# Ordering the start of each layer's feed-forward matmuls after the paired layernorm stage, in a hand-synchronised six-layer attention and FFN kernel

A Trainium2 kernel in raw Bass, reviewed for correctness before it was run.

## The reference

~~~python
import numpy as np
import jax
import jax.numpy as jnp
def _softmax(x, axis=-1):
    return jax.nn.softmax(x, axis=axis)
def _gelu(x):
    return jax.nn.gelu(x, approximate=True)
def _silu(x):
    return jax.nn.silu(x)
def _sigmoid(x):
    return jax.nn.sigmoid(x)
def _layernorm(x, axis=-1, eps=1e-05):
    m = jnp.mean(x, axis=axis, keepdims=True)
    v = jnp.var(x, axis=axis, keepdims=True)
    return (x - m) / jnp.sqrt(v + eps)
def _scatter_add(tgt, idx, src, axis=0):
    return tgt.at[idx].add(src)
def _segment_sum(src, seg, n):
    return jax.ops.segment_sum(src, seg, n)
kernel_name = 'mk_adaln_ffn_d1_seqx_r8_2c72b3'
def setup_inputs(seed: int=0):
    np.random.seed(seed)
    _w = jnp.asarray
    def _rec_inputs():
        import jax
        import jax.numpy as jnp
        _rk = jax.random.key(seed)
        x = 7.22e-05 + 1 * jax.random.normal(jax.random.fold_in(_rk, 1), (32, 128, 128), jnp.float32)
        _lenS = 128 - jax.random.randint(jax.random.fold_in(_rk, 7), (32,), 0, max(1, 128 // 4) + 1, jnp.int32)
        _lenS2 = 128 - jax.random.randint(jax.random.fold_in(_rk, 8), (32,), 0, max(1, 128 // 4) + 1, jnp.int32)
        fside_BxSxS_0 = 4.13588e-05 + 0.999923 * jax.random.normal(jax.random.fold_in(_rk, 11), (32, 128, 128), jnp.float32)
        itok_B_18_1004 = jax.random.randint(jax.random.fold_in(_rk, 12), (32,), 18, 1005, jnp.int32)
        return (x, fside_BxSxS_0, itok_B_18_1004)
    x, fside_BxSxS_0, itok_B_18_1004 = _rec_inputs()
    def _L0_cond_setup():
        import jax, jax.numpy as jnp
        import numpy as np
        B, L1, L2, DIN, DOUT, H = (8, 128, 128, 128, 128, 16)
        DH = DOUT // H
        SCALE = 1.0 / np.sqrt(DH).astype(np.float32)
        key = jax.random.key(seed)
        ks = jax.random.split(key, 13)
        s = 0.02
        return {'seq1': jax.random.normal(ks[0], (B, L1, DIN), jnp.float32), 'seq2': jax.random.normal(ks[1], (B, L2, DIN), jnp.float32), 'seq_len1': jax.random.randint(ks[2], (B,), 1, L1 + 1, jnp.int32), 'Wq': jax.random.normal(ks[3], (DIN, DOUT), jnp.float32) * s, 'bq': jnp.zeros((DOUT,), jnp.float32), 'Wk': jax.random.normal(ks[4], (DIN, DOUT), jnp.float32) * s, 'bk': jnp.zeros((DOUT,), jnp.float32), 'Wv': jax.random.normal(ks[5], (DIN, DOUT), jnp.float32) * s, 'bv': jnp.zeros((DOUT,), jnp.float32), 'Wo': jax.random.normal(ks[6], (DOUT, DOUT), jnp.float32) * s, 'bo': jnp.zeros((DOUT,), jnp.float32), 'b_prev': jax.random.normal(ks[7], (1, 1, DIN), jnp.float32) * s, 'b_self': jax.random.normal(ks[8], (1, 1, DIN), jnp.float32) * s}
    _L0_cond_all = _L0_cond_setup()
    _L0_cond_in = {k: v for k, v in _L0_cond_all.items() if k in ('Wq', 'bq', 'Wk', 'bk', 'Wv', 'bv', 'Wo', 'bo', 'b_prev', 'b_self')}
    del _L0_cond_all
    def _L0_ffn_setup():
        import jax, jax.numpy as jnp
        import numpy as np
        DIM = 128
        DEPTH = 6
        HEADS = 16
        DIM_HEAD = 64
        WINDOW = 32
        INNER = HEADS * DIM_HEAD
        DIM_INNER = int(DIM * 4 * 2 / 3)
        QK_SCALE = 8.0
        def shift_tokens(t):
            a, s = jnp.split(t, 2, -1)
            s = jnp.pad(s, ((0, 0), (1, 0), (0, 0)))[:, :-1]
            return jnp.concatenate([a, s], -1)
        def l2norm(t):
            return t / jnp.maximum(jnp.linalg.norm(t, axis=-1, keepdims=True), 1e-12)
        def rotate_half(x):
            x1, x2 = jnp.split(x, 2, -1)
            return jnp.concatenate([-x2, x1], -1)
        def rotary_tables(n):
            half = jnp.arange(0, DIM_HEAD, 2, dtype=jnp.float32)
            inv_freq = 1.0 / 10000.0 ** (half / DIM_HEAD)
            t = jnp.arange(n, dtype=jnp.float32)
            freqs = t[:, None] * inv_freq[None, :]
            freqs = jnp.concatenate([freqs, freqs], -1)
            base_scale = (half + 0.4 * DIM_HEAD) / (1.4 * DIM_HEAD)
            power = (t - n // 2) / (WINDOW // 2)
            scale = base_scale[None, :] ** power[:, None]
            scale = jnp.concatenate([scale, scale], -1)
            return (freqs, scale)
        def local_attention(q, k, v):
            b, h, n, d = q.shape
            w = WINDOW
            nw = n // w
            bq = q.reshape(b, h, nw, w, d)
            bk = k.reshape(b, h, nw, w, d)
            bv = v.reshape(b, h, nw, w, d)
            def look(t):
                p = jnp.pad(t, ((0, 0), (0, 0), (1, 0), (0, 0), (0, 0)))
                return jnp.concatenate([p[:, :, :nw], p[:, :, 1:]], axis=3)
            bk2, bv2 = (look(bk), look(bv))
            seq = jnp.arange(n).reshape(nw, w)
            seq_p = jnp.pad(seq, ((1, 0), (0, 0)), constant_values=-1)
            jt = jnp.concatenate([seq_p[:nw], seq_p[1:]], axis=1)
            it = seq[:, :, None]
            jb = jt[:, None, :]
            mask = (it < jb) | (it > jb + w) | (jb == -1)
            sim = jnp.einsum('bhwie,bhwje->bhwij', bq, bk2) * QK_SCALE
            sim = jnp.where(mask, -jnp.finfo(sim.dtype).max, sim)
            attn = jax.nn.softmax(sim, -1)
            out = jnp.einsum('bhwij,bhwje->bhwie', attn, bv2)
            return out.reshape(b, h, n, d)
        def attn_layer(x, Wqkv, qs, ksc, Wo):
            b, n, _ = x.shape
            qkv = x @ Wqkv
            q, k, v = jnp.split(qkv, 3, -1)
            sh = lambda t: t.reshape(b, n, HEADS, DIM_HEAD).transpose(0, 2, 1, 3)
            q, k, v = (sh(q), sh(k), sh(v))
            q = l2norm(q) * qs
            k = l2norm(k) * ksc
            freqs, scale = rotary_tables(n)
            cos, sin = (jnp.cos(freqs), jnp.sin(freqs))
            q = q * cos * scale + rotate_half(q) * sin * scale
            inv = 1.0 / scale
            k = k * cos * inv + rotate_half(k) * sin * inv
            out = local_attention(q, k, v)
            out = out.transpose(0, 2, 1, 3).reshape(b, n, INNER)
            return out @ Wo
        def ffn_layer(x, g, bln, W1, b1, W2, b2):
            mu = x.mean(-1, keepdims=True)
            var = ((x - mu) ** 2).mean(-1, keepdims=True)
            xn = (x - mu) / jnp.sqrt(var + 1e-05) * g + bln
            hg = xn @ W1 + b1
            a, gate = jnp.split(hg, 2, -1)
            return a * jax.nn.gelu(gate, approximate=False) @ W2 + b2
        key = jax.random.key(seed)
        ks = jax.random.split(key, 8)
        B, N = (2, 256)
        init = lambda k, shape: jax.random.normal(k, shape, jnp.float32) * 0.02
        return {'x': jax.random.normal(ks[0], (B, N, DIM), jnp.float32), 'Wqkv': init(ks[1], (DEPTH, DIM, 3 * INNER)), 'q_scale': jnp.ones((DEPTH, DIM_HEAD), jnp.float32), 'k_scale': jnp.ones((DEPTH, DIM_HEAD), jnp.float32), 'Wo': init(ks[2], (DEPTH, INNER, DIM)), 'ln_g': jnp.ones((DEPTH, DIM), jnp.float32), 'ln_b': jnp.zeros((DEPTH, DIM), jnp.float32), 'W1': init(ks[3], (DEPTH, DIM, 2 * DIM_INNER)), 'b1': jnp.zeros((DEPTH, 2 * DIM_INNER), jnp.float32), 'W2': init(ks[4], (DEPTH, DIM_INNER, DIM)), 'b2': jnp.zeros((DEPTH, DIM), jnp.float32)}
    _L0_ffn_all = _L0_ffn_setup()
    _L0_ffn_in = {k: v for k, v in _L0_ffn_all.items() if k in ('Wqkv', 'q_scale', 'k_scale', 'Wo', 'ln_g', 'ln_b', 'W1', 'b1', 'W2', 'b2')}
    del _L0_ffn_all
    return {'x': x, 'fside_BxSxS_0': fside_BxSxS_0, 'itok_B_18_1004': itok_B_18_1004, 'L0_cond_Wq': _L0_cond_in['Wq'], 'L0_cond_bq': _L0_cond_in['bq'], 'L0_cond_Wk': _L0_cond_in['Wk'], 'L0_cond_bk': _L0_cond_in['bk'], 'L0_cond_Wv': _L0_cond_in['Wv'], 'L0_cond_bv': _L0_cond_in['bv'], 'L0_cond_Wo': _L0_cond_in['Wo'], 'L0_cond_bo': _L0_cond_in['bo'], 'L0_cond_b_prev': _L0_cond_in['b_prev'], 'L0_cond_b_self': _L0_cond_in['b_self'], 'L0_ffn_Wqkv': _L0_ffn_in['Wqkv'], 'L0_ffn_q_scale': _L0_ffn_in['q_scale'], 'L0_ffn_k_scale': _L0_ffn_in['k_scale'], 'L0_ffn_Wo': _L0_ffn_in['Wo'], 'L0_ffn_ln_g': _L0_ffn_in['ln_g'], 'L0_ffn_ln_b': _L0_ffn_in['ln_b'], 'L0_ffn_W1': _L0_ffn_in['W1'], 'L0_ffn_b1': _L0_ffn_in['b1'], 'L0_ffn_W2': _L0_ffn_in['W2'], 'L0_ffn_b2': _L0_ffn_in['b2']}
def reference(x, fside_BxSxS_0, itok_B_18_1004, L0_cond_Wq, L0_cond_bq, L0_cond_Wk, L0_cond_bk, L0_cond_Wv, L0_cond_bv, L0_cond_Wo, L0_cond_bo, L0_cond_b_prev, L0_cond_b_self, L0_ffn_Wqkv, L0_ffn_q_scale, L0_ffn_k_scale, L0_ffn_Wo, L0_ffn_ln_g, L0_ffn_ln_b, L0_ffn_W1, L0_ffn_b1, L0_ffn_W2, L0_ffn_b2):
    import jax
    import jax.numpy as jnp
    def _L0_cond_ref(seq1, seq2, seq_len1, Wq, bq, Wk, bk, Wv, bv, Wo, bo, b_prev, b_self):
        import jax, jax.numpy as jnp
        import numpy as np
        B, L1, L2, DIN, DOUT, H = (8, 128, 128, 128, 128, 16)
        DH = DOUT // H
        SCALE = 1.0 / np.sqrt(DH).astype(np.float32)
        b, l1, _ = seq1.shape
        l2 = seq2.shape[1]
        query = seq2 + b_self
        key = jnp.concatenate([seq1 + b_prev, seq2 + b_self], 1)
        value = jnp.concatenate([seq1, seq2], 1)
        q = (query @ Wq + bq).reshape(b, l2, H, DH).transpose(0, 2, 1, 3)
        k = (key @ Wk + bk).reshape(b, l1 + l2, H, DH).transpose(0, 2, 1, 3)
        v = (value @ Wv + bv).reshape(b, l1 + l2, H, DH).transpose(0, 2, 1, 3)
        score_prev = jnp.einsum('bhqd,bhkd->bhqk', q, k[:, :, :l1]) * SCALE
        score_self = (q * k[:, :, l1:]).sum(-1, keepdims=True) * SCALE
        mask = jnp.arange(l1)[None, :] < seq_len1[:, None]
        score_prev = jnp.where(mask[:, None, None, :], score_prev, -jnp.inf)
        score = jnp.concatenate([score_prev, score_self], -1)
        weights = jax.nn.softmax(score, axis=-1)
        attn = jnp.einsum('bhqk,bhkd->bhqd', weights[..., :-1], v[:, :, :l1])
        attn = attn + weights[..., -1:] * v[:, :, l1:]
        attn = attn.transpose(0, 2, 1, 3).reshape(b, l2, H * DH)
        return attn @ Wo + bo
    def _L0_ffn_ref(x, Wqkv, q_scale, k_scale, Wo, ln_g, ln_b, W1, b1, W2, b2):
        import jax, jax.numpy as jnp
        import numpy as np
        DIM = 128
        DEPTH = 6
        HEADS = 16
        DIM_HEAD = 64
        WINDOW = 32
        INNER = HEADS * DIM_HEAD
        DIM_INNER = int(DIM * 4 * 2 / 3)
        QK_SCALE = 8.0
        def shift_tokens(t):
            a, s = jnp.split(t, 2, -1)
            s = jnp.pad(s, ((0, 0), (1, 0), (0, 0)))[:, :-1]
            return jnp.concatenate([a, s], -1)
        def l2norm(t):
            return t / jnp.maximum(jnp.linalg.norm(t, axis=-1, keepdims=True), 1e-12)
        def rotate_half(x):
            x1, x2 = jnp.split(x, 2, -1)
            return jnp.concatenate([-x2, x1], -1)
        def rotary_tables(n):
            half = jnp.arange(0, DIM_HEAD, 2, dtype=jnp.float32)
            inv_freq = 1.0 / 10000.0 ** (half / DIM_HEAD)
            t = jnp.arange(n, dtype=jnp.float32)
            freqs = t[:, None] * inv_freq[None, :]
            freqs = jnp.concatenate([freqs, freqs], -1)
            base_scale = (half + 0.4 * DIM_HEAD) / (1.4 * DIM_HEAD)
            power = (t - n // 2) / (WINDOW // 2)
            scale = base_scale[None, :] ** power[:, None]
            scale = jnp.concatenate([scale, scale], -1)
            return (freqs, scale)
        def local_attention(q, k, v):
            b, h, n, d = q.shape
            w = WINDOW
            nw = n // w
            bq = q.reshape(b, h, nw, w, d)
            bk = k.reshape(b, h, nw, w, d)
            bv = v.reshape(b, h, nw, w, d)
            def look(t):
                p = jnp.pad(t, ((0, 0), (0, 0), (1, 0), (0, 0), (0, 0)))
                return jnp.concatenate([p[:, :, :nw], p[:, :, 1:]], axis=3)
            bk2, bv2 = (look(bk), look(bv))
            seq = jnp.arange(n).reshape(nw, w)
            seq_p = jnp.pad(seq, ((1, 0), (0, 0)), constant_values=-1)
            jt = jnp.concatenate([seq_p[:nw], seq_p[1:]], axis=1)
            it = seq[:, :, None]
            jb = jt[:, None, :]
            mask = (it < jb) | (it > jb + w) | (jb == -1)
            sim = jnp.einsum('bhwie,bhwje->bhwij', bq, bk2) * QK_SCALE
            sim = jnp.where(mask, -jnp.finfo(sim.dtype).max, sim)
            attn = jax.nn.softmax(sim, -1)
            out = jnp.einsum('bhwij,bhwje->bhwie', attn, bv2)
            return out.reshape(b, h, n, d)
        def attn_layer(x, Wqkv, qs, ksc, Wo):
            b, n, _ = x.shape
            qkv = x @ Wqkv
            q, k, v = jnp.split(qkv, 3, -1)
            sh = lambda t: t.reshape(b, n, HEADS, DIM_HEAD).transpose(0, 2, 1, 3)
            q, k, v = (sh(q), sh(k), sh(v))
            q = l2norm(q) * qs
            k = l2norm(k) * ksc
            freqs, scale = rotary_tables(n)
            cos, sin = (jnp.cos(freqs), jnp.sin(freqs))
            q = q * cos * scale + rotate_half(q) * sin * scale
            inv = 1.0 / scale
            k = k * cos * inv + rotate_half(k) * sin * inv
            out = local_attention(q, k, v)
            out = out.transpose(0, 2, 1, 3).reshape(b, n, INNER)
            return out @ Wo
        def ffn_layer(x, g, bln, W1, b1, W2, b2):
            mu = x.mean(-1, keepdims=True)
            var = ((x - mu) ** 2).mean(-1, keepdims=True)
            xn = (x - mu) / jnp.sqrt(var + 1e-05) * g + bln
            hg = xn @ W1 + b1
            a, gate = jnp.split(hg, 2, -1)
            return a * jax.nn.gelu(gate, approximate=False) @ W2 + b2
        for i in range(DEPTH):
            x = attn_layer(shift_tokens(x), Wqkv[i], q_scale[i], k_scale[i], Wo[i]) + x
            x = ffn_layer(shift_tokens(x), ln_g[i], ln_b[i], W1[i], b1[i], W2[i], b2[i]) + x
        return x
    x = x + _L0_ffn_ref(_L0_cond_ref(x, fside_BxSxS_0, itok_B_18_1004, L0_cond_Wq, L0_cond_bq, L0_cond_Wk, L0_cond_bk, L0_cond_Wv, L0_cond_bv, L0_cond_Wo, L0_cond_bo, L0_cond_b_prev, L0_cond_b_self), L0_ffn_Wqkv, L0_ffn_q_scale, L0_ffn_k_scale, L0_ffn_Wo, L0_ffn_ln_g, L0_ffn_ln_b, L0_ffn_W1, L0_ffn_b1, L0_ffn_W2, L0_ffn_b2)
    return x
_drawn_inputs = setup_inputs
def setup_inputs(seed=0):
    import zlib
    import numpy as np
    out = dict(_drawn_inputs(seed))
    spreads = {'L0_cond_bq': (0.0, 0.8),
     'L0_cond_bk': (0.0, 0.8),
     'L0_cond_bv': (0.0, 0.327),
     'L0_cond_bo': (0.0, 0.1),
     'L0_ffn_q_scale': (1.0, 0.6),
     'L0_ffn_k_scale': (1.0, 0.6),
     'L0_ffn_ln_g': (1.0, 0.6),
     'L0_ffn_ln_b': (0.0, 0.8),
     'L0_ffn_b1': (0.0, 0.46),
     'L0_ffn_b2': (0.0, 0.1)}
    factors = {'fside_BxSxS_0': 8.0,
     'L0_cond_Wq': 8.0,
     'L0_cond_Wk': 8.0,
     'L0_cond_Wv': 8.0,
     'L0_cond_b_prev': 8.0,
     'L0_cond_b_self': 8.0}
    for name, (base, spread) in spreads.items():
        noise = np.random.default_rng([zlib.crc32(name.encode()), seed]).standard_normal(out[name].shape)
        drawn = base * np.exp(spread * noise) if base else spread * noise
        out[name] = jnp.asarray(drawn.astype(out[name].dtype))
    for name, factor in factors.items():
        out[name] = (out[name] * factor).astype(out[name].dtype)
    return out
~~~

## The kernel before

This version failed with a data race:

~~~text
PsumBankConflict: PSUM bank conflict (core 0): PE WRITE(bank2) and the earlier Activation READ(bank2) both use PSUM bank 2, partitions 0-31, and nothing orders them: the earlier instruction is Activation instruction #1589 and engine PE is only synchronized with Activation instructions through #1588. Two engines may not access one 2048-byte PSUM bank within the same 32-partition quadrant at the same time, reads included and whether or not their bytes overlap (here partitions 0-127 on Activation and 0-127 on PE): the bank is one single-ported RAM per partition and the hardware does not arbitrate. On trn2 the NEFF runs to completion and NRT reports TRAINIUM_NC_ERROR_TYPE_PSUM_COLLISION (NRT_EXEC_COMPLETED_WITH_ERR, code 1004), a colliding read can return corrupted data and a colliding Activation or DVE write is mostly dropped; measured for every pairing of a PE write, an Activation read or write and a DVE read or write in one block, clean across quadrants and across banks. Order the two with a semaphore wait, or put them on different banks. (neuron-cc's scheduler fences such pairs, in a pass concourse does not run; Tile serializes the accesses to each PSUM bank.)
Prior Instruction I-1541 : ACT Activation wait:S[var_done]>=R[Activation_tmp_1532] out=[dt.float32@lv_set:[[1024, 128], [1, 512]]] in=[dt.float32@bank2_set:[[512, 128], [1, 512]], dt.float32@eps_set:[[1, 128], [1, 1]], 1, 0] func=ActivationFunctionType.Ln  update:S[lv_done]++1
[cut]
~~~

Parts that the change does not touch are left out, as marked.

~~~python
from contextlib import ExitStack
import concourse.bass as bass
from concourse import mybir
F32 = mybir.dt.float32
BF16 = mybir.dt.bfloat16
I32 = mybir.dt.int32
ALU = mybir.AluOpType
ACT = mybir.ActivationFunctionType
AX = mybir.AxisListType
NEG = -1.0e30
EXP_LN = "natural_log_exp_and_others"
def build(nc, t):
    B, N, D = t["x"].shape
    L = t["Wqkv"].shape[0]
    DH = t["q_scale"].shape[1]
    INNER = t["Wo"].shape[1]
    H = INNER // DH
    HC = 16
    DC = D // HC
    FI = t["W2"].shape[1]
    FCH = [(c, min(128, FI - c)) for c in range(0, FI, 128)]
    GB = 4
    NG = B // GB
    HG = 4
    assert D == 128 and N == 128 and H == 16 and DH == 64 and len(FCH) == 3
    with ExitStack() as ctx:
        def sb(name, shape, dt=F32):
            return ctx.enter_context(nc.sbuf_tensor(name, shape, dt))
        def sem(name):
            return ctx.enter_context(nc.semaphore(name))
# ... lines 31 to 69 left out
        xg = sb("xg", [128, 2, 512])
        xn = sb("xn", [128, NG, 512])
        gate = sb("gate", [128, 3, 512])
        hid = sb("hid", [128, 3, 512])
# ... lines 74 to 99 left out
        bank = [ctx.enter_context(nc.psum_tensor(f"bank{i}", [128, 512], F32)) for i in range(8)]
        PJ = bank[0:2]
        TR = bank[2:4]
        SC = bank[4:6]
        PT = bank[6]
        OB = bank[7]
# ... lines 106 to 144 left out
        xg_done = sem("xg_done")
        xn_done = sem("xn_done")
        up_done = sem("up_done")
        gate_done = sem("gate_done")
# ... lines 149 to 188 left out
        def _(sp):
# ... lines 190 to 217 left out
            with sp.Fori(1, L) as l:
                sp.wait_ge(resid_done, l * B)
                load_attn(l)
                sp.wait_ge(ffn_done, l * NG)
                load_ffn(l)
            sp.wait_ge(ffn_done, L * NG)
            sp.dma_start(xall[:, :, :], t["x"].rearrange("b t d -> t b d")).then_inc(y_load, 16)
            with sp.Fori(0, NG) as k:
                sp.wait_ge(y_done, k + 1)
                sp.dma_start(t["out"][bass.ds(k * GB, GB), :, :].rearrange("b t d -> t b d"), xall[:, bass.ds(k * GB, GB), :]).then_inc(y_store, 16)
            sp.wait_ge(y_store, NG * 16)
        @block.tensor
        def _(pe):
            def mm(out, lhsT, rhs, start=True, stop=True, group=True):
                return nc.tensor.matmul(out, lhsT, rhs, start=start, stop=stop, skip_group_check=not group)
            def c_transpose(n, first):
                pe.wait_ge(ld_xin, n * 32 + 32)
                if not first:
                    pe.wait_ge(c_sT, n)
                nc.tensor.transpose(PJ[0][:, 0:128], xin[:, 0, :], ident[:, :])
                nc.tensor.transpose(PJ[0][:, 128:256], xin[:, 1, :], ident[:, :]).then_inc(c_tx, 1)
            def c_project(n, first):
                pe.wait_ge(c_sbT, n + 1)
                if not first:
                    pe.wait_ge(c_qke, n * 2)
                mm(PJ[1][:, 0:128], cw[:, 0, :], sbT[:, 1, :])
                mm(PJ[1][:, 128:384], cw[:, 1, :], sbT[:, :, :].rearrange("p a b -> p (a b)")).then_inc(c_qk, 1)
                if not first:
                    pe.wait_ge(c_ve, n * 2)
                mm(TR[0][:, 0:128], sT[:, 0, :], cw[:, 2, :])
                mm(TR[0][:, 128:256], sT[:, 1, :], cw[:, 2, :]).then_inc(c_vp, 1)
            def c_self_scores(n, first):
                pe.wait_ge(c_prod, n + 1)
                if not first:
                    pe.wait_ge(c_out, n)
                mm(TR[1][:, 0:HC], qk_self[:, :], hsel[:, :]).then_inc(c_self, 1)
            def c_scores(m, g, first):
                if g == 0:
                    pe.wait_ge(c_mrow, m + 1)
                    pe.wait_ge(c_km, m + 1)
                if g >= 2 or not first:
                    pe.wait_ge(c_prob, m * 4 + g - 1)
                mm(SC[g % 2][:, :], ones_row[:, :], mrow[:, :, :].rearrange("p a b -> p (a b)"), stop=True, group=False)
                mm(SC[g % 2][:, :], cq[:, :], km[:, 4 * g:4 * g + 4, :].rearrange("p a b -> p (a b)"), start=False, group=False).then_inc(c_sc, 1)
            def c_probT(m, g, first):
                pe.wait_ge(c_prob, m * 4 + g + 1)
                if g or not first:
                    pe.wait_ge(c_pt, m * 4 + g)
                for k in range(HG):
                    last = nc.tensor.transpose(PT[:, k * 128:(k + 1) * 128], prob[:, g % 2, k, :], ident[:, :])
                last.then_inc(c_ptp, 1)
            def c_av_(m, g, first):
                pe.wait_ge(c_pt, m * 4 + g + 1)
                if g == 0:
                    pe.wait_ge(c_ve, m * 2 + 2)
                    if not first:
                        pe.wait_ge(c_tail, m * 3)
                for k in range(HG):
                    h = HG * g + k
                    last = mm(OB[:, 9 * h:9 * h + 9], probT[:, g % 2, k, :], cv[:, h, :])
                last.then_inc(c_av, 1)
            def c_output(m):
                pe.wait_ge(c_att, m + 1)
                nc.tensor.transpose(TR[1][:, 128:256], att[:, :, :].rearrange("p a b -> p (a b)"), ident[:, :]).then_inc(c_ta, 1)
                pe.wait_ge(c_attT, m + 1)
                mm(TR[1][:, 256:384], cw[:, 3, :], attT[:, :]).then_inc(c_wo, 1)
            def c_iteration(n, m, first):
                if n is not None:
                    c_transpose(n, m is None)
                if m is not None:
                    c_scores(m, 0, first)
                    c_scores(m, 1, first)
                if n is not None:
                    c_project(n, m is None)
                if m is not None:
                    c_probT(m, 0, first)
                    c_scores(m, 2, first)
                    c_probT(m, 1, first)
                    c_av_(m, 0, first)
                    c_scores(m, 3, first)
                    c_av_(m, 1, first)
                    c_probT(m, 2, first)
                    c_av_(m, 2, first)
                    c_probT(m, 3, first)
                    c_av_(m, 3, first)
                    c_output(m)
                if n is not None:
                    c_self_scores(n, m is None)
            pe.wait_ge(ld_const, 80)
            pe.wait_ge(ld_cond, 176)
            pe.wait_ge(const_dve, 8)
            c_iteration(0, None, True)
            c_iteration(1, 0, True)
            with pe.Fori(2, B) as n:
                c_iteration(n, n - 1, False)
            c_iteration(None, B - 1, False)
            def project(it, c, first):
                if c == 0:
                    pe.wait_ge(xs_done, it * 2 + 2)
                if c >= 2:
                    pe.wait_ge(rot_done, it * 4 + c - 1)
                elif not first:
                    pe.wait_ge(v_done, it * 2 - 1 + c)
                mm(PJ[c % 2][:, :], xs[:, :], wqkv[:, 512 * c:512 * c + 512]).then_inc(proj_done, 1)
            def transpose_qk(jt, i, first):
                c = (i % 2) * 2 + i // 2
                pe.wait_ge(qk_done, jt * 4 + c + 1)
                if i >= 2:
                    pe.wait_ge(qkT_done, jt * 4 + i - 1)
                elif not first:
                    pe.wait_ge(resid_done, jt) if i == 0 else pe.wait_ge(oT_done, jt * 2)
                for k in range(4):
                    last = nc.tensor.transpose(TR[i % 2][:, k * 128:(k + 1) * 128], uv[:, c, 0, k * 128:(k + 1) * 128], ident[:, :])
                last.then_inc(qkT_psum, 1)
            def scores(jt, g, first):
                pe.wait_ge(qkT_done, jt * 4 + 2 + 2 * (g // 2))
                if g >= 2 or not first:
                    pe.wait_ge(prob_done, jt * 4 + g - 1)
                mm(SC[g % 2][:, :], identb[:, :], maskb[:, :, :].rearrange("p a b -> p (a b)"), stop=True, group=False)
                for k, h in enumerate(heads(g)):
                    r = slice(64 * (h % 2), 64 * (h % 2) + 64)
                    last = mm(SC[g % 2][:, k * 128:(k + 1) * 128], qT[r, h // 2, :], kT[r, h // 2, :],
                              start=False, stop=True, group=False)
                last.then_inc(score_done, 1)
            def transpose_prob(jt, g, first):
                pe.wait_ge(prob_done, jt * 4 + g + 1)
                if g or not first:
                    pe.wait_ge(probT_done, jt * 4 + g)
                for k in range(HG):
                    last = nc.tensor.transpose(PT[:, k * 128:(k + 1) * 128], prob[:, g % 2, k, :], ident[:, :])
                last.then_inc(probT_psum, 1)
            def times_v(jt, g, first):
                pe.wait_ge(probT_done, jt * 4 + g + 1)
                if g == 0:
                    pe.wait_ge(v_done, jt * 2 + 2)
                if g or not first:
                    pe.wait_ge(o_done, jt * 4 + g)
                for k, h in enumerate(heads(g)):
                    last = mm(OB[:, 65 * k:65 * k + 65], probT[:, g % 2, k, :], v[:, h, :])
                last.then_inc(av_done, 1)
            def transpose_o(jt, i):
                pe.wait_ge(o_done, jt * 4 + 2 * i + 2)
                pe.wait_ge(qkT_done, jt * 4 + 3 + i)
                for k in range(4):
                    c = 4 * i + k
                    last = nc.tensor.transpose(TR[i][:, k * 128:(k + 1) * 128],
                                               o[:, 2 * c:2 * c + 2, :].rearrange("p a b -> p (a b)"), ident[:, :])
                last.then_inc(oT_psum, 1)
            def out_project(jt):
                pe.wait_ge(oT_done, jt * 2 + 2)
                for c in range(8):
                    last = mm(TR[0][:, 0:128], wo[:, c, :], oT[:, c, :], start=c == 0, stop=c == 7)
                last.then_inc(wo_done, 1)
            def attention(it, jt, first):
                P, S = it is not None, jt is not None
                if S:
                    transpose_qk(jt, 0, first)
                    transpose_qk(jt, 1, first)
                if P:
                    project(it, 0, not S)
                if S:
                    scores(jt, 0, first)
                    transpose_qk(jt, 2, first)
                    scores(jt, 1, first)
                    transpose_qk(jt, 3, first)
                if P:
                    project(it, 1, not S)
                if S:
                    transpose_prob(jt, 0, first)
                    scores(jt, 2, first)
                if P:
                    project(it, 2, not S)
                if S:
                    times_v(jt, 0, first)
                    transpose_prob(jt, 1, first)
                    scores(jt, 3, first)
                if P:
                    project(it, 3, not S)
                if S:
                    times_v(jt, 1, first)
                    transpose_o(jt, 0)
                    transpose_prob(jt, 2, first)
                if P:
                    project(it, 4, not S)
                if S:
                    times_v(jt, 2, first)
                    transpose_prob(jt, 3, first)
                if P:
                    project(it, 5, not S)
                if S:
                    times_v(jt, 3, first)
                    transpose_o(jt, 1)
                    out_project(jt)
            def norm_pair(kt, first):
                for p in range(2):
                    pe.wait_ge(sx_done, (kt + p) * 2 + 2)
                    if not first:
                        pe.wait_ge(xc_done, kt - 1 + p)
                    mm(PJ[p][:, :], mean_w[:, :], sx[:, p, :, :].rearrange("p a b -> p (a b)")).then_inc(mean_done, 1)
                for p in range(2):
                    pe.wait_ge(xq_done, kt + p + 1)
                    if not first:
                        pe.wait_ge(lv_done, kt - 1 + p)
                    mm(TR[p][:, :], mean_w[:, :], xq[:, p, :]).then_inc(var_done, 1)
            def ffn_group(k, kt, first):
                pe.wait_ge(xn_done, kt + 1)
                for j, (c0, w) in enumerate(FCH):
                    if not first:
                        pe.wait_ge(hid_done, kt * 3 - 2 + j)
                    x_in = xn[:, bass.ds(k, 1), :].rearrange("p a b -> p (a b)")
                    mm(bank[2 * j][0:w, :], w1[:, FI + c0:FI + c0 + w], x_in).then_inc(up_done, 1)
                    mm(bank[2 * j + 1][0:w, :], w1[:, c0:c0 + w], x_in).then_inc(up_done, 1)
                if not first:
                    pe.wait_ge(ffn_done, kt)
                for j, (c0, w) in enumerate(FCH):
                    pe.wait_ge(hid_done, kt * 3 + 1 + j)
                    last = mm(bank[6][:, :], w2[0:w, j, :], hid[0:w, j, :], start=j == 0, stop=j == 2)
                last.then_inc(down_done, 1)
            with pe.Fori(0, L) as l:
                pe.wait_ge(ld_attn, l * 64 + 64)
                attention(l * B, None, True)
                attention(l * B + 1, l * B, True)
                with pe.Fori(2, B) as n:
                    it = pe.snap(l * B + n)
                    attention(it, it - 1, False)
                attention(None, l * B + (B - 1), False)
                pe.wait_ge(ld_ffn, l * 64 + 64)
                norm_pair(l * NG, True)
                with pe.Fori(1, NG // 2) as k:
                    norm_pair(l * NG + k * 2, False)
                ffn_group(0, l * NG, True)
                with pe.Fori(1, NG) as k:
                    ffn_group(k, l * NG + k, False)
            def result(k, p, first):
                pe.wait_ge(y_copy, k + 1)
                if not first:
                    pe.wait_ge(y_done, k - 1)
                for i in range(GB):
                    last = nc.tensor.transpose(PJ[p][:, i * 128:(i + 1) * 128], sx[:, p, i, :], ident[:, :])
                last.then_inc(y_psum, 1)
            result(0, 0, True)
            result(1, 1, True)
            with pe.Fori(1, NG // 2) as k:
                result(k * 2, 0, False)
                result(k * 2 + 1, 1, False)
        @block.scalar
        def _(act):
            nc.scalar.preload_act_table_set(EXP_LN)
            def c_values(n, first):
                act.wait_ge(c_vp, n + 1)
                if not first:
                    act.wait_ge(c_av, n * 4)
                    act.wait_ge(c_tail, n * 3)
                nc.scalar.copy(cv[:, :, 0:DC], TR[0][:, 0:128].rearrange("p (a b) -> p a b", a=HC)).then_inc(c_ve, 1)
                nc.scalar.copy(cvs[:, :, :].rearrange("p a b -> p (a b)"), TR[0][:, 128:256]).then_inc(c_ve, 1)
            def c_exp(m, g, first):
                act.wait_ge(c_max, m * 4 + g + 1)
                if g >= 2 or not first:
                    act.wait_ge(c_ptp, m * 4 + g - 1)
                for k in range(HG):
                    h = HG * g + k
                    last = nc.scalar.activation(prob[:, g % 2, k, :], SC[g % 2][:, k * 128:(k + 1) * 128], ACT.Exp,
                                                bias=cnm[:, h:h + 1])
                last.then_inc(c_prob, 1)
            def c_exp_self(m):
                act.wait_ge(c_ds, m + 1)
                nc.scalar.activation(eself[:, :], dself[:, :], ACT.Exp).then_inc(c_es, 1)
            def c_iteration(n, m, first):
                if m is not None:
                    for g in range(4):
                        c_exp(m, g, first)
                    c_exp_self(m)
                if n is not None:
                    c_values(n, m is None)
            c_iteration(0, None, True)
            c_iteration(1, 0, True)
            with act.Fori(2, B) as n:
                c_iteration(n, n - 1, False)
            c_iteration(None, B - 1, False)
            def copy_qkT(jt, i):
                act.wait_ge(qkT_psum, jt * 4 + i + 1)
                dst = (qT, kT)[i % 2]
                nc.scalar.copy(dst[:, 4 * (i // 2):4 * (i // 2) + 4, :].rearrange("p a b -> p (a b)"), TR[i % 2][:, :]).then_inc(qkT_done, 1)
            def square(it, c, first):
                act.wait_ge(proj_done, it * 6 + c + 1)
                if not first:
                    act.wait_ge(ss_done, it * 4 - 3 + c)
                nc.scalar.activation(sq[:, c, :], PJ[c % 2][:, :], ACT.Square).then_inc(sq_done, 1)
            def inverse_norms(it):
                act.wait_ge(ssm_done, it + 1)
                nc.scalar.activation(lnss[:, :], ssm[:, :], ACT.Ln).then_inc(ln_done, 1)
                act.wait_ge(ln_done, it + 1)
                nc.scalar.activation(rnorm[:, :], lnss[:, :], ACT.Exp, scale=-0.5).then_inc(rnorm_done, 1)
            def copy_v(it, c, first):
                act.wait_ge(proj_done, it * 6 + c + 1)
                if not first and c == 4:
                    act.wait_ge(av_done, it * 4)
                nc.scalar.copy(v[:, 8 * (c - 4):8 * (c - 4) + 8, 0:DH],
                               PJ[c % 2][:, :].rearrange("p (a b) -> p a b", a=8)).then_inc(v_done, 1)
            def exps(jt, g, first):
                act.wait_ge(max_done, jt * 4 + g + 1)
                if g >= 2 or not first:
                    act.wait_ge(probT_psum, jt * 4 + g - 1)
                for k in range(HG):
                    last = nc.scalar.activation(prob[:, g % 2, k, :], SC[g % 2][:, k * 128:(k + 1) * 128], ACT.Exp,
                                                bias=nmax[:, g, k:k + 1])
                last.then_inc(prob_done, 1)
            def copy_oT(jt, i):
                act.wait_ge(oT_psum, jt * 2 + i + 1)
                nc.scalar.copy(oT[:, 4 * i:4 * i + 4, :].rearrange("p a b -> p (a b)"), TR[i][:, :]).then_inc(oT_done, 1)
            def attention(it, jt, first):
                P, S = it is not None, jt is not None
                if S:
                    copy_qkT(jt, 0)
                    copy_qkT(jt, 1)
                if P:
                    square(it, 0, not S)
                if S:
                    copy_qkT(jt, 2)
                    exps(jt, 0, first)
                    copy_qkT(jt, 3)
                if P:
                    square(it, 1, not S)
                if S:
                    exps(jt, 1, first)
                if P:
                    square(it, 2, not S)
                if S:
                    exps(jt, 2, first)
                if P:
                    square(it, 3, not S)
                if S:
                    exps(jt, 3, first)
                    copy_oT(jt, 0)
                if P:
                    inverse_norms(it)
                if P:
                    copy_v(it, 4, not S)
                    copy_v(it, 5, not S)
                if S:
                    copy_oT(jt, 1)
            def norm_pair(kt):
                for p in range(2):
                    act.wait_ge(xc_done, kt + p + 1)
                    nc.scalar.activation(xq[:, p, :], xc[:, p, :], ACT.Square).then_inc(xq_done, 1)
                for p in range(2):
                    act.wait_ge(var_done, kt + p + 1)
                    nc.scalar.activation(lv[:, p, :], TR[p][:, :], ACT.Ln, bias=eps[:, :]).then_inc(lv_done, 1)
                for p in range(2):
                    act.wait_ge(lv_done, kt + p + 1)
                    nc.scalar.activation(rstd[:, p, :], lv[:, p, :], ACT.Exp, scale=-0.5).then_inc(rstd_done, 1)
            def ffn_group(kt, first):
                for j, (c0, w) in enumerate(FCH):
                    act.wait_ge(up_done, kt * 6 + 2 * j + 1)
                    if not first:
                        act.wait_ge(hid_done, kt * 3 - 2 + j)
                    nc.scalar.activation(gate[0:w, j, :], bank[2 * j][0:w, :], ACT.Gelu,
                                         bias=par[0:w, 3 + j:4 + j]).then_inc(gate_done, 1)
            with act.Fori(0, L) as l:
                nc.scalar.preload_act_table_set(EXP_LN)
                attention(l * B, None, True)
                attention(l * B + 1, l * B, True)
                with act.Fori(2, B) as n:
                    it = act.snap(l * B + n)
                    attention(it, it - 1, False)
                attention(None, l * B + (B - 1), False)
                with act.Fori(0, NG // 2) as k:
                    norm_pair(l * NG + k * 2)
                nc.scalar.preload_act_table(ACT.Gelu)
                act.wait_ge(ld_ffn, l * 64 + 64)
                ffn_group(l * NG, True)
                with act.Fori(1, NG) as k:
                    ffn_group(l * NG + k, False)
        @block.vector
        def _(dve):
            nc.vector.memset(eps[:, :], 1e-5).then_inc(const_dve, 1)
            nc.vector.memset(resid[:, :, 0:1], 0.0).then_inc(const_dve, 1)
            nc.vector.memset(v[:, :, DH:DH + 1], 1.0).then_inc(const_dve, 1)
            nc.vector.memset(cv[:, :, DC:DC + 1], 1.0).then_inc(const_dve, 1)
            nc.vector.memset(mean_w[:, :], 1.0 / D).then_inc(const_dve, 1)
            nc.vector.memset(ones_row[:, :], 1.0).then_inc(const_dve, 1)
            dve.wait_ge(ld_const, 80)
            nc.vector.tensor_copy(identb[:, :], ident[:, :]).then_inc(const_dve, 1)
            nc.vector.tensor_copy(maskb[:, :, :], maskf[:, :].unsqueeze(1).to_broadcast([128, HG, 128])).then_inc(const_dve, 1)
            dve.wait_ge(ld_cond, 176)
            nc.vector.tensor_copy(lenf[:, :], leni[:, :]).then_inc(const_dve, 1)
            dve.wait_ge(const_dve, 9)
            def c_front_a(n, first):
                dve.wait_ge(c_tx, n + 1)
                if not first:
                    dve.wait_ge(c_vp, n)
                    dve.wait_ge(c_sbT, n)
                nc.vector.tensor_copy(sT[:, :, :].rearrange("p a b -> p (a b)"), PJ[0][:, 0:256]).then_inc(c_sT, 1)
            def c_front_b(n, first):
                dve.wait_ge(c_qk, n + 1)
                if not first:
                    dve.wait_ge(c_sc, n * 4)
                    dve.wait_ge(c_km, n)
                    dve.wait_ge(c_prod, n)
                nc.vector.tensor_scalar(cq[:, :], PJ[1][:, 0:128], cb[:, 0:1], DC ** -0.5, ALU.add, ALU.mult).then_inc(c_qke, 1)
                nc.vector.tensor_scalar(ck[:, :, :].rearrange("p a b -> p (a b)"), PJ[1][:, 128:384], cb[:, 1:2], None, ALU.add).then_inc(c_qke, 1)
                nc.vector.tensor_scalar(mrow[:, :, :].rearrange("p a b -> p (a b)"), iota4[:, :, :].rearrange("p a b -> p (a b)"),
                                        lenf[:, bass.ds(n, 1)], NEG, ALU.is_ge, ALU.mult).then_inc(c_mrow, 1)
            def c_front_c(n):
                dve.wait_ge(c_self, n + 1)
                nc.vector.tensor_scalar(nself[:, :], TR[1][:, 0:HC], -1.0, None, ALU.mult).then_inc(c_nself, 1)
# ... lines 624 to 722 left out
            def attention(n, it, m, jt, first):
                P, S = it is not None, jt is not None
# ... lines 725 to 747 left out
                if S:
# ... lines 749 to 751 left out
                    add_resid(m, jt)
            def norm_pair(k, kt, first):
                for p in range(2):
                    if not first:
                        dve.wait_ge(xc_done, kt - 1 + p)
                        dve.wait_ge(mean_done, kt - 1 + p)
                    for half, off in ((0, 1), (1, 0)):
                        r = slice(64 * half, 64 * half + 64)
                        nc.vector.tensor_copy(sx[r, p, :, :], resid[r, bass.ds((k + p) * GB, GB), off:off + N]).then_inc(sx_done, 1)
                for p in range(2):
                    dve.wait_ge(mean_done, kt + p + 1)
                    dve.wait_ge(sx_done, (kt + p) * 2 + 2)
                    if not first:
                        dve.wait_ge(xg_done, kt - 1 + p)
                    nc.vector.tensor_tensor(xc[:, p, :], sx[:, p, :, :].rearrange("p a b -> p (a b)"), PJ[p][:, :], ALU.subtract).then_inc(xc_done, 1)
                for p in range(2):
                    dve.wait_ge(rstd_done, kt + p + 1)
                    if not first:
                        dve.wait_ge(xn_done, kt - 1 + p)
                    nc.vector.scalar_tensor_tensor(out=xg[:, p, :], in0=xc[:, p, :], scalar=par[:, 7:8], in1=rstd[:, p, :],
                                                   op0=ALU.mult, op1=ALU.mult).then_inc(xg_done, 1)
                for p in range(2):
                    dve.wait_ge(xg_done, kt + p + 1)
                    nc.vector.tensor_scalar(xn[:, bass.ds(k + p, 1), :], xg[:, p:p + 1, :], par[:, 8:9], None, ALU.add).then_inc(xn_done, 1)
            def ffn_group(k, kt):
                for j, (c0, w) in enumerate(FCH):
                    dve.wait_ge(up_done, kt * 6 + 2 * j + 2)
                    dve.wait_ge(gate_done, kt * 3 + j + 1)
                    nc.vector.scalar_tensor_tensor(out=hid[0:w, j, :], in0=bank[2 * j + 1][0:w, :], scalar=par[0:w, j:j + 1],
                                                   in1=gate[0:w, j, :], op0=ALU.add, op1=ALU.mult).then_inc(hid_done, 1)
                dve.wait_ge(down_done, kt + 1)
                r = resid[:, bass.ds(k * GB, GB), 1:1 + N]
                nc.vector.scalar_tensor_tensor(out=r, in0=bank[6][:, :].rearrange("p (a b) -> p a b", a=GB), scalar=par[:, 6:7],
                                               in1=r, op0=ALU.add, op1=ALU.add).then_inc(ffn_done, 1)
            with dve.Fori(0, L) as l:
# ... lines 787 to 798 left out
                dve.wait_ge(resid_done, l * B + B)
                norm_pair(0, l * NG, True)
                with dve.Fori(1, NG // 2) as k:
                    norm_pair(k * 2, l * NG + k * 2, False)
                ffn_group(0, l * NG)
                with dve.Fori(1, NG) as k:
                    ffn_group(k, l * NG + k)
                dve.wait_ge(ffn_done, l * NG + NG)
            def result(k, p, first):
                if not first:
# ... lines 809 to 818 left out
            result_sum(1, 1)
            with dve.Fori(1, NG // 2) as k:
                for p in range(2):
                    result(k * 2 + p, p, False)
# ... lines 823 to 861 left out
def _constants(N, DH, HC, D):
# ... lines 863 to 881 left out
    iota = np.tile(np.arange(N, dtype=f), 4).reshape(1, 4, N)
    return {"c_ident": np.eye(128, dtype=f), "c_mask": mask, "c_rot": rot, "c_hsel": hsel, "c_iota": iota}
def kernel(**inputs):
# ... lines 885 to 899 left out
    L, FI = b1.shape[0], b1.shape[1] // 2
# ... lines 901 to 910 left out
    t = {k: nc.dram_tensor(f"in_{k}", w.shape, _mybir.dt.from_np(w.dtype), kind="ExternalInput").ap() for k, w in arrays.items()}
    t["out"] = nc.dram_tensor("out", a["x"].shape, _mybir.dt.from_np(a["x"].dtype), kind="ExternalOutput").ap()
# ... lines 913 to 916 left out
~~~

## The change

The feed-forward phase reuses PSUM banks 0 to 5, and the paired layernorm before it uses banks 0 to 3 as `PJ` and `TR`. The first feed-forward group of each layer now waits until all `NG` normalised groups of that layer are finished. Every mean and variance bank has then been read before the up-projection writes it. Later groups keep their per-group wait, because their bank reuse is already ordered by `hid_done` and `ffn_done`.

~~~diff
--- before.py
+++ after.py
@@ -419,9 +419,9 @@
                     if not first:
                         pe.wait_ge(lv_done, kt - 1 + p)
                     mm(TR[p][:, :], mean_w[:, :], xq[:, p, :]).then_inc(var_done, 1)
             def ffn_group(k, kt, first):
-                pe.wait_ge(xn_done, kt + 1)
+                pe.wait_ge(xn_done, kt + NG if first else kt + 1)
                 for j, (c0, w) in enumerate(FCH):
                     if not first:
                         pe.wait_ge(hid_done, kt * 3 - 2 + j)
                     x_in = xn[:, bass.ds(k, 1), :].rearrange("p a b -> p (a b)")
~~~

## The check

The check is the build for the chip, then a run in the instruction-level simulator with its race detector on. The run must end, and the outputs must be finite and agree with the reference within bounds. The ways it can end:

A. it passes
B. a data race: two accesses to the same memory (SBUF, PSUM or DRAM) that nothing orders, a PSUM bank conflict among them
C. a semaphore race: a wait that different increments can meet, or an increment or clear that is not ordered with a wait and can change what the wait sees
D. deadlock or hang: instructions wait on each other for ever, whether the build finds the cycle, the simulator stops, or the run times out
E. NaN or inf turns up in an output or on the way
F. wrong values: finite, but they differ from the reference by more than the check allows
G. a read of memory that was never written or still holds another tile's data, or an access out of bounds
H. the build refuses the kernel: no space, an operand or instruction that the hardware rules do not allow, or a check of the builder such as low-precision accumulation
I. the chip stops the program with an error

## The review, before the run

**The changed wait.** With B=32 and GB=4, NG is 8. DVE raises `xn_done` once per `p` over four pairs, so 8 per layer. With `kt = l * NG`, `kt + NG` is 8, 16, ..., 48, exactly the end of layer `l`. The conditional parses as `(kt + NG) if first else (kt + 1)`. Only DVE increments this semaphore.

**What it orders.**
- The last `xn` waits `xg_done`. Each `xg` waits `rstd_done, kt + p + 1`, and ACT's `rstd` Exp waits `lv_done, kt + p + 1`.
- PE is therefore behind every `Ln` read of `TR[p]` (banks 2, 3), including the pair-3 read named in the report.
- DVE's `xc` reads of `PJ[p]` (banks 0, 1) come earlier in the same chain.
- The Trainium skill's page "PSUM — Partial Sum Buffer" says two engines may not touch one bank and quadrant together. Nothing of the norm stage is now left in banks 0 to 3.
- Banks 4 and 5 were last read in attention, which DVE closes with `dve.wait_ge(resid_done, l * B + B)` before any `sx`. For bank 6, PE has waited `probT_done`.

**Deadlock.** PE issues all four `norm_pair`s before `ffn_group(0, ...)`. ACT and DVE also finish all pairs before their FFN code. No norm step waits on `up_done`, `gate_done` or `hid_done`, so 8 is always reached.

**Norm pair reuse.**
- `sx[p]`: rewritten after `xc_done` and `mean_done, kt - 1 + p`. Safe.
- `xc`, `rstd`, `lv`: the next `xc` waits `xg_done, kt - 1 + p`, itself after `rstd_done`. ACT's next writes wait `xc_done`. Safe.
- `xq`: ACT already waited `var_done` of the previous pair. Safe.
- `TR[p]` and `PJ[p]` between pairs: `lv_done` and `xc_done, kt - 1 + p`. The counts match.

**FFN groups, not reached before.**
- `up_done` rises 6 per group. ACT waits `kt*6+2j+1` and DVE `kt*6+2j+2`, matching the issue order.
- Group kt-1 leaves `hid_done` at `kt*3-2+j` after chunk j, which is PE's wait before rewriting banks 2j and 2j+1. DVE's `hid` waited `gate_done`, so ACT's read is covered.
- Bank 6: `ffn_done, kt`. `hid` reuse: DVE passed `down_done`. `gate` reuse: `hid_done`. Safe.
- FI is 341, so the last chunk has w=85. Every operand is cut to `0:w`, so no unwritten rows are read.

**Layer changes, also not reached before.** DVE ends a layer with `dve.wait_ge(ffn_done, l * NG + NG)`, having waited `down_done` (PE) and `gate_done` (ACT). PE's next `project` waits `xs_done`, and ACT waits `proj_done`. That acts as a barrier, so `first=True` may skip its waits when l>0. Counters use global `it` and `kt`, contiguous over layers. SP reloads after `resid_done, l * B` and `ffn_done, l * NG`. DVE's use of `par` is also covered by PE's `ld_ffn` wait through `mean_done`.

**Result.** PE reuses `PJ[p]` after `y_done, k - 1`, the count left by group k-2. The visible DVE order issues sums 0 and 1 before the loop, so there is no cycle.

**Numerics.** The shift offsets (1 for channels 0 to 63, 0 for 64 to 127) match `shift_tokens`. The gate uses columns FI onward and an exact Gelu; `par` columns 0 to 8 are used consistently. Visible arithmetic is fp32 apart from the identity, `ones_row` and the masks, and -1e30 survives bf16 well enough.

**Least trust.** The omitted DVE attention body and the DVE result code run past layer 0 for the first time, so a stale `first` guard or a value error could hide there. The visible layer barrier makes a race unlikely.

A 0.78, B 0.08, C 0.02, D 0.03, E 0.02, F 0.05, G 0.01, H 0.01, I 0.00

Forecast: A

## The result

The version passed the check.

## Why

The run before the change stopped on one pair: a PE write to bank 2, and an earlier ACT `Ln` read of it. Bank 2 is `TR[0]`, the `p = 0` variance bank, and also `bank[2 * j]` for `j = 1` in the FFN. Only the last pair's `Ln` can have been open. Between pairs PE waits `pe.wait_ge(lv_done, kt - 1 + p)` before it writes `TR[p]` again, but after the fourth pair no `norm_pair` follows to do so.

The old `xn_done` wait of `kt + 1` asked for one normalised group of eight, which the first pair already gives. Banks 0 and 1 were in better order even then. PE's `pe.wait_ge(xq_done, kt + p + 1)` follows ACT's `Square`, which follows `act.wait_ge(xc_done, kt + p + 1)`, so DVE had already read `PJ[p]`. Banks 2 and 3 had no such closer, which fits the report naming bank 2.

The changed line is `pe.wait_ge(xn_done, kt + NG if first else kt + 1)`. B = 32 and GB = 4 give NG = 8, and four pairs raise `xn_done` by two each. In layer l the wait asks for 8(l + 1), which only the fourth pair reaches. The last `xn` waits `xg_done`, `xg` waits `rstd_done`, and the `Exp` that raises it waits `lv_done`. Both `Ln` reads are therefore complete when PE passes.

The wait can be met. PE issues every `norm_pair` before `ffn_group(0, l * NG, True)`, and no visible step of the norm stage waits on an FFN semaphore.

Later groups do not need the longer wait:
- Banks 0 to 5: `pe.wait_ge(hid_done, kt * 3 - 2 + j)` is the count after chunk j of the previous group. DVE's `hid` has read bank 2j+1 and has itself waited `gate_done`, so ACT's read of bank 2j is covered too.
- Bank 6: `pe.wait_ge(ffn_done, kt)` orders the next down-projection after DVE's addition into `resid`.

For attention's last use, PE had waited `prob_done` for the score banks (4, 5) and `probT_done` for bank 6.

Small slips, none of them run:
- `kt + NG` on every group would hang. In layer 0, PE's `ffn_group(1, ...)` would wait for 9. In code order DVE's `ffn_group` for that group comes before the next layer's `norm_pair`, and it waits for `up_done` from PE. The count would stay at 8.
- `kt + NG - 2` is 6 in layer 0, the end of the third pair. The last `Ln` would be open again.
- `kt + NG - 1` would still cover the banks, since DVE issues both `xg` before either `xn` of a pair.

Across layers, DVE ends with `dve.wait_ge(ffn_done, l * NG + NG)`. The waits that tie the next layer's `xs` to it lie partly in omitted lines, so that barrier is inferred. The pass shows that the race detector reported nothing in the simulated run and that the outputs agreed with the reference within the bounds. It does not show which omitted line does which part, how close the values came to the bounds, or what overlap the longer wait costs. The two runs differ only in this line, so it decides the reported conflict.

## On a chip

The ordering rests on semaphore waits in the code, so it should not depend on engine timing, but no chip run is shown. The Trainium skill's page "ScalarE: Activation LUTs" says that `Exp` and similar functions come from approximating tables. The chip's numerical margin for `Exp`, `Ln` and `Gelu` is not shown.

## The review in hindsight

The review forecast A and was right. The deciding step was following the last `xn` back through `xg_done`, `rstd_done` and `lv_done` to the `Ln` read named in the report, and counting 8 increments per layer against `kt + NG`. It also checked that nothing in the norm stage waits on the FFN, which closed the deadlock question.

One argument was looser than it needed to be. Banks 4 and 5 were closed with `dve.wait_ge(resid_done, l * B + B)`, but the link from that line to ACT's reads of the score banks runs through omitted lines. The direct closer is PE's own `pe.wait_ge(prob_done, jt * 4 + g + 1)` in `transpose_prob`, passed for all four g. The conclusion stands.

Leaving the remaining doubt with the omitted DVE attention body and result code was fair, since those lines could not be traced.

## What to carry to other kernels

When one phase of a kernel reuses PSUM banks of an earlier phase, the first write must wait for the last reader of each bank, not only for its own input to be ready. A wait inside a loop that protects the next trip does not cover the last trip's own accesses, so look for the missing closer at the loop's end. When a wait is raised to a phase total, count the increments, and check that no increment needed depends on the waiter going on.
